# Adjacency masks split into a small row-mask buffer for the row maxima and transposed masks for the score tiles, with a new item schedule

A Trainium2 kernel in raw Bass, reviewed for correctness before it was run.

## The reference

~~~python
import numpy as np
import jax
import jax.numpy as jnp
def _softmax(x, axis=-1):
    return jax.nn.softmax(x, axis=axis)
def _gelu(x):
    return jax.nn.gelu(x, approximate=True)
def _silu(x):
    return jax.nn.silu(x)
def _sigmoid(x):
    return jax.nn.sigmoid(x)
def _layernorm(x, axis=-1, eps=1e-05):
    m = jnp.mean(x, axis=axis, keepdims=True)
    v = jnp.var(x, axis=axis, keepdims=True)
    return (x - m) / jnp.sqrt(v + eps)
def _scatter_add(tgt, idx, src, axis=0):
    return tgt.at[idx].add(src)
def _segment_sum(src, seg, n):
    return jax.ops.segment_sum(src, seg, n)
kernel_name = 'mk_adj_resnorm_d1_adj_r2_a34b3f'
def setup_inputs(seed: int=0):
    np.random.seed(seed)
    _w = jnp.asarray
    def _rec_inputs():
        import jax
        import jax.numpy as jnp
        _gk = jax.random.key(seed)
        x = -0.000929 + 1 * jax.random.normal(jax.random.fold_in(_gk, 1), (8, 1024, 128), jnp.float32)
        _a = jax.random.bernoulli(jax.random.fold_in(_gk, 2), 0.015625, (8, 1024, 1024))
        adj = _a.astype(jnp.int32)
        return (x, adj)
    x, adj = _rec_inputs()
    def _L0_gnn_setup():
        import jax, jax.numpy as jnp
        import numpy as np
        B, N, E, H = (2, 1024, 128, 4)
        DK = E // H
        key = jax.random.key(seed)
        ks = jax.random.split(key, 7)
        xav = lambda k, shape, fan_in, fan_out: jax.random.uniform(k, shape, minval=-1.0, maxval=1.0, dtype=jnp.float32) * np.sqrt(6.0 / (fan_in + fan_out))
        return {'node_embeddings': jax.random.normal(ks[0], (B, N, E), dtype=jnp.float32), 'adjacency_matrices': jax.random.randint(ks[1], (B, N, N), 0, 2, dtype=jnp.int32), 'Wq': xav(ks[2], (H, E, DK), E, DK), 'Wk': xav(ks[3], (H, E, DK), E, DK), 'Wv': xav(ks[4], (H, E, DK), E, DK), 'Wo': xav(ks[5], (E, E), E, E), 'bo': jnp.zeros((E,), dtype=jnp.float32)}
    _L0_gnn_all = _L0_gnn_setup()
    _L0_gnn_in = {k: v for k, v in _L0_gnn_all.items() if k in ('Wq', 'Wk', 'Wv', 'Wo', 'bo')}
    del _L0_gnn_all
    return {'x': x, 'adj': adj, 'L0_gnn_Wq': _L0_gnn_in['Wq'], 'L0_gnn_Wk': _L0_gnn_in['Wk'], 'L0_gnn_Wv': _L0_gnn_in['Wv'], 'L0_gnn_Wo': _L0_gnn_in['Wo'], 'L0_gnn_bo': _L0_gnn_in['bo']}
def reference(x, adj, L0_gnn_Wq, L0_gnn_Wk, L0_gnn_Wv, L0_gnn_Wo, L0_gnn_bo):
    import jax
    import jax.numpy as jnp
    def _L0_gnn_ref(node_embeddings, adjacency_matrices, Wq, Wk, Wv, Wo, bo):
        import jax, jax.numpy as jnp
        import numpy as np
        B, N, E, H = (2, 1024, 128, 4)
        DK = E // H
        Q = jnp.einsum('bnd,hde->bhne', node_embeddings, Wq)
        K = jnp.einsum('bnd,hde->bhne', node_embeddings, Wk)
        V = jnp.einsum('bnd,hde->bhne', node_embeddings, Wv)
        scale = 1.0 / np.sqrt(DK).astype(np.float32)
        scores = jnp.einsum('bhne,bhme->bhnm', Q, K) * scale
        mask = adjacency_matrices[:, None, :, :] > 0
        scores = jnp.where(mask, scores, -jnp.inf)
        attn = jax.nn.softmax(scores, axis=-1)
        heads = jnp.einsum('bhnm,bhme->bhne', attn, V)
        concat = heads.transpose(0, 2, 1, 3).reshape(node_embeddings.shape[0], node_embeddings.shape[1], E)
        return concat @ Wo.T + bo
    x = _layernorm(x + _L0_gnn_ref(x, adj, L0_gnn_Wq, L0_gnn_Wk, L0_gnn_Wv, L0_gnn_Wo, L0_gnn_bo), axis=-1)
    return x
_drawn_inputs = setup_inputs
def setup_inputs(seed=0):
    import zlib
    import numpy as np
    out = dict(_drawn_inputs(seed))
    spreads = {'L0_gnn_bo': (0.0, 0.1)}
    factors = {}
    for name, (base, spread) in spreads.items():
        noise = np.random.default_rng([zlib.crc32(name.encode()), seed]).standard_normal(out[name].shape)
        drawn = base * np.exp(spread * noise) if base else spread * noise
        out[name] = jnp.asarray(drawn.astype(out[name].dtype))
    for name, factor in factors.items():
        out[name] = (out[name] * factor).astype(out[name].dtype)
    return out
~~~

## The kernel before

This version passed the check below.

~~~python
from contextlib import ExitStack
import concourse.bass as bass
from concourse import mybir
F32 = mybir.dt.float32
F32R = mybir.dt.float32r
BF16 = mybir.dt.bfloat16
I32 = mybir.dt.int32
ALU = mybir.AluOpType
ACT = mybir.ActivationFunctionType
P = 128
MASKED = -1e30
LOWEST = -1e20
EPS = 1e-5
def build_kernel(nc, x, x_cols, adj, wq, wk, wv, wo_t, bo, out):
    B, N, E = x.shape
    H = wq.shape[1] // 32
    DK = E // H
    SCALE = float(DK) ** -0.5
    HALF = 512
    STEPS = B * N // HALF
    NB = HALF // P
    MT = N // P
    TILES = MT * H
    SUMMED = 4
    RING = 4
    SHIFT_ROW = 3 * DK
    STACK_DMAS = 3 * H * 2
    ADDS = (SUMMED - 1) * (MT // SUMMED)
    assert (E, H, DK, N) == (128, 4, 32, 1024)
    adj_blocks = adj.rearrange("b (t p) m -> (b t) p m", p=P)
    x_steps = x.rearrange("b (t c p) e -> (b t) p c e", p=P, c=NB)
    out_steps = out.rearrange("b (t c p) e -> (b t) p c e", p=P, c=NB)
    def order(s):
        after = {j: [] for j in range(TILES)}
        if s < STEPS - 1:
            for i, j in enumerate((0, 1, 3, 5, 8, 9, 12, 13, 16, 18, 20, 22)):
                after[j].append(("max", 1, 1 + i // H, i % H))
            after[24].append(("shift",))
            after[25].append(("copy", "shift"))
        if s % 2 == 0 and s < STEPS - 2:
            for kind, j in (("q", 6), ("k", 10), ("v", 14)):
                after[j].append((kind,))
                after[j + 1].append(("copy", kind))
                if kind != "v":
                    after[j + 1].append(("low", kind))
        if s < STEPS - 2:
            for h, j in enumerate((26, 28, 30, 31)):
                after[j].append(("max", 2, 0, h))
            after[0].append(("adj", 2))
            for c, j in enumerate((4, 13, 21, 29)):
                after[j].append(("mask", 2, c))
        for i in range(MT // SUMMED):
            for g in range(i * SUMMED + 1, i * SUMMED + SUMMED):
                after[H * g + H - 1].append(("add", g))
        after[26].append(("denoms", s, 0))
        if s >= 1:
            after[5].append(("drain", 0))
            after[9].append(("denoms", s - 1, 1))
            after[11].append(("drain", 1))
            for c, j in enumerate((12, 14, 17, 19)):
                after[j].append(("recip", c))
            after[20].append(("divide",))
            after[27].append(("project",))
            after[30].append(("pow",))
        if s >= 2:
            after[2].append(("norm", 2))
        items = []
        for j in range(TILES):
            items.append(("scores", j))
            if j % H == H - 1:
                g = j // H - 1
                if g >= 0:
                    items.append(("values", s, g))
                elif s >= 1:
                    items.append(("values", s - 1, MT - 1))
            items += after[j]
        return items
    JOBS = ("max", "shift", "q", "k", "v", "project")
    BEFORE = ([("adj", 1), ("q",), ("copy", "q"), ("k",), ("copy", "k"), ("low", "q"), ("low", "k"), ("v",), ("copy", "v")]
              + [("mask", 1, c) for c in range(NB)] + [("adj", 2)]
              + [("max", 1, c, h) for c in range(NB) for h in range(H)] + [("shift",), ("copy", "shift")]
              + [("mask", 2, c) for c in range(NB)] + [("max", 2, 0, h) for h in range(H)])
    AFTER = ([("values", STEPS - 1, MT - 1), ("drain", 0), ("norm", 2), ("denoms", STEPS - 1, 1), ("drain", 1)]
             + [("recip", c) for c in range(NB)] + [("divide",), ("project",), ("pow",), ("norm", 1)])
    def jobs_in(items):
        return sum(i[0] in JOBS for i in items)
    first_job = {-1: 0, 0: jobs_in(BEFORE)}
    for s in range(STEPS):
        first_job[s + 1] = first_job[s] + jobs_in(order(s))
    LOOP = 3
    PER = first_job[6] - first_job[2]
    assert PER == first_job[10] - first_job[6] == first_job[14] - first_job[10] and PER % 2 == 0
    with ExitStack() as ctx:
        def sb(name, shape, dt):
            return ctx.enter_context(nc.sbuf_tensor(name, shape, dt))
        def sem(name):
            return ctx.enter_context(nc.semaphore(name))
        ident = sb("ident", [P, P], F32)
        ident_bf = sb("ident_bf", [P, P], BF16)
        ones = sb("ones", [P, DK], F32)
        wq_sb = sb("wq_sb", [P, P], F32)
        wk_sb = sb("wk_sb", [P, P], F32)
        wv_sb = sb("wv_sb", [P, P], F32)
        wo_sb = sb("wo_sb", [P, P], F32)
        bo_sb = sb("bo_sb", [P, E], F32)
        minus_half = sb("minus_half", [P, NB], F32)
        adj_in = sb("adj_in", [P, 2, N], I32)
        mask = sb("mask", [P, 4, NB, N], BF16)
        x_t = sb("x_t", [P, N], F32)
        q_hi = sb("q_hi", [P, N], F32R)
        q_lo = sb("q_lo", [P, N], F32R)
        k_hi = sb("k_hi", [P, N], F32R)
        k_lo = sb("k_lo", [P, N], F32R)
        q_stack = [sb(f"q_stack{i}", [SHIFT_ROW + 1, 2, H, HALF], F32R) for i in range(2)]
        k_stack = [sb(f"k_stack{i}", [SHIFT_ROW + 1, H, N], F32R) for i in range(2)]
        values = [sb(f"values{i}", [P, MT, P], F32) for i in range(2)]
        masked_scores = sb("masked_scores", [P, 2, N], BF16)
        row_max = sb("row_max", [P, H, NB], F32)
        shift_t = sb("shift_t", [NB, H * P], F32R)
        probs = sb("probs", [P, RING, H, HALF], F32)
        prob_sums = sb("prob_sums", [P, MT // SUMMED, H, HALF], F32)
        heads_sum = sb("heads_sum", [P, HALF], F32)
        denoms = sb("denoms", [P, HALF], F32)
        recips = sb("recips", [P, HALF], F32)
        concat = sb("concat", [P, HALF], F32)
        x_res = sb("x_res", [P, NB, E], F32)
        res_bias = sb("res_bias", [P, NB, E], F32)
        y = sb("y", [P, NB, E], F32)
        stats = sb("stats", [P, NB, 6], F32)
        moments = sb("moments", [P, NB, 2], F32)
        var_eps = sb("var_eps", [P, NB], F32)
        rstd = sb("rstd", [P, NB], F32)
        y_norm = sb("y_norm", [P, 2, NB, E], F32)
        job = [ctx.enter_context(nc.psum_tensor(f"job{i}", [P, N], F32)) for i in range(2)]
        scores = [ctx.enter_context(nc.psum_tensor(f"scores{i}", [P, HALF], F32)) for i in range(2)]
        heads_acc = ctx.enter_context(nc.psum_tensor("heads_acc", [P, HALF], F32))
        denom_acc = ctx.enter_context(nc.psum_tensor("denom_acc", [P, HALF], F32))
        qk_weights_loaded = sem("qk_weights_loaded")
        weights_loaded = sem("weights_loaded")
        x_loaded = sem("x_loaded")
        res_loaded = sem("res_loaded")
        adj_loaded = [sem(f"adj_loaded{i}") for i in range(2)]
        stacks_loaded = sem("stacks_loaded")
        shift_loaded = sem("shift_loaded")
        stored = [sem(f"stored{i}") for i in range(2)]
        sums_added = sem("sums_added")
        denoms_done = sem("denoms_done")
        fills = sem("fills")
        consts = sem("consts")
        masks_made = sem("masks_made")
        job_full = [sem(f"job_full{i}") for i in range(2)]
        job_free = [sem(f"job_free{i}") for i in range(2)]
        scores_ready = sem("scores_ready")
        probs_ready = sem("probs_ready")
        values_done = sem("values_done")
        hi_ready = sem("hi_ready")
        v_ready = sem("v_ready")
        lo_ready = sem("lo_ready")
        shift_t_ready = sem("shift_t_ready")
        drained = sem("drained")
        recips_ready = sem("recips_ready")
        res_bias_ready = sem("res_bias_ready")
        concat_ready = sem("concat_ready")
        stats_ready = sem("stats_ready")
        moments_ready = sem("moments_ready")
        var_ready = sem("var_ready")
        rstd_ready = sem("rstd_ready")
        norm_ready = sem("norm_ready")
        waited = sem("waited")
        block = ctx.enter_context(nc.Block())
        def count(turn, s, per, more=0):
            n = max(per * s + more, 0)
            return n if isinstance(turn, int) else turn * (4 * per) + n
        def graphs(turn, s, per, more=0):
            n = max(per * (s // 2) + more, 0)
            return n if isinstance(turn, int) else turn * (2 * per) + n
        def settle(eng, turn):
            if not isinstance(turn, int):
                eng.sem_inc(waited, 1)
        def uses(turn, n):
            return n // 2 if isinstance(turn, int) else turn * (PER // 2) + n // 2
        def run(eng, part):
            def items(turn, s, listed):
                n, of = first_job[s], {}
                for item in listed:
                    if item[0] in JOBS:
                        of[item[0]] = n
                    part(turn, s, item, of[item[1]] if item[0] in ("copy", "low") else n)
                    n += item[0] in JOBS
            items(0, -1, BEFORE)
            for s in range(2):
                items(0, s, order(s))
            with eng.Fori(0, LOOP) as turn:
                for s in range(2, 6):
                    items(turn, s, order(s))
            for s in range(4 * LOOP + 2, STEPS):
                items(0, s, order(s))
            items(0, STEPS, AFTER)
        def fill_stack(eng, turn, s, which):
            to = s + 2 if s >= 0 else 0
            hi, lo = (q_hi, q_lo) if which == "q" else (k_hi, k_lo)
            eng.wait_ge(lo_ready, graphs(turn, to, 2, 1 if which == "q" else 2))
            settle(eng, turn)
            if s >= 1:
                eng.wait_ge(scores_ready, count(turn, s, TILES))
                settle(eng, turn)
            for h in range(H):
                for row, part in enumerate((hi, lo, hi) if which == "q" else (hi, hi, lo)):
                    src = part[DK * h:DK * h + DK, :].bitcast(F32)
                    if which == "q":
                        dst = q_stack[(to // 2) % 2][DK * row:DK * row + DK, :, h, :].bitcast(F32)
                        src = src.rearrange("p (t n) -> p t n", t=2)
                    else:
                        dst = k_stack[(to // 2) % 2][DK * row:DK * row + DK, h, :].bitcast(F32)
                    eng.dma_start(dst, src).then_inc(stacks_loaded, 16)
        @block.sync
        def _(sp):
            sp.dma_start(x_t[:], x_cols[0]).then_inc(x_loaded, 16)
            sp.dma_start(wq_sb[:], wq).then_inc(qk_weights_loaded, 16)
            sp.dma_start(wk_sb[:], wk).then_inc(qk_weights_loaded, 16)
            sp.dma_start(wv_sb[:], wv).then_inc(weights_loaded, 16)
            sp.dma_start(wo_sb[:], wo_t).then_inc(weights_loaded, 16)
            sp.dma_start(bo_sb[:], bo.partition_broadcast(P)).then_inc(weights_loaded, 16)
            def part(turn, s, item, n):
                if item == ("scores", 0) and s % 2 == 0 and s < STEPS - 2:
                    sp.wait_ge(v_ready, graphs(turn, s + 2, 1))
                    settle(sp, turn)
                    sp.dma_start(x_t[:], x_cols[graphs(turn, s + 2, 1)]).then_inc(x_loaded, 16)
                if item[0] == "low" and (item[1] == "q" or s >= 0):
                    fill_stack(sp, turn, s, item[1])
                if item[0] == "adj":
                    to = s + item[1]
                    for c in range(2):
                        if to > 0:
                            sp.wait_ge(masks_made, count(turn, to, NB, c - 1))
                            settle(sp, turn)
                        sp.dma_start(adj_in[:, c, :], adj_blocks[count(turn, to, NB, c)]).then_inc(adj_loaded[c], 16)
                if item[0] == "mask" and item[2] < 2:
                    to, c = s + item[1], item[2]
                    sp.wait_ge(masks_made, count(turn, to, NB, c + 1))
                    settle(sp, turn)
                    sp.dma_start(adj_in[:, c, :], adj_blocks[count(turn, to, NB, c + 2)]).then_inc(adj_loaded[c], 16)
                if item == ("copy", "shift"):
                    sp.wait_ge(shift_t_ready, count(turn, s + 1, 1, 1))
                    settle(sp, turn)
                    for c in range(NB):
                        dst = q_stack[((s + 1) // 2) % 2][SHIFT_ROW:SHIFT_ROW + 1, (s + 1) % 2, :, c * P:c * P + P]
                        sp.dma_start(dst.bitcast(F32), shift_t[c:c + 1, :].bitcast(F32)
                                     .rearrange("p (h n) -> p h n", h=H)).then_inc(shift_loaded, 16)
                if item == ("scores", 2):
                    sp.wait_ge(res_bias_ready, count(turn, s, 1))
                    settle(sp, turn)
                    sp.dma_start(x_res[:], x_steps[count(turn, s, 1)]).then_inc(res_loaded, 16)
                if item[0] == "norm":
                    d = item[1]
                    sp.wait_ge(norm_ready, count(turn, s - d, NB, NB))
                    k = (s - d) % 2
                    settle(sp, turn)
                    sp.dma_start(out_steps[count(turn, s - d, 1)], y_norm[:, k]).then_inc(stored[k], 16)
            run(sp, part)
            for k in range(2):
                sp.wait_ge(stored[k], 16 * STEPS // 2)
        @block.gpsimd
        def _(pool):
            for k, t in enumerate((ident, ident_bf)):
                nc.gpsimd.memset(t[:], 0.0).then_inc(consts, 1)
                pool.wait_ge(consts, 2 * k + 1)
                nc.gpsimd.affine_select(out=t[:], in_=t[:], compare_op=ALU.not_equal, fill=1.0, base=0,
                                        pattern=[[-1, P]], channel_multiplier=1).then_inc(consts, 1)
            def part(turn, s, item, n):
                if item[0] == "add":
                    g = item[1]
                    i, k = g // SUMMED, g % SUMMED
                    so_far = (SUMMED - 1) * i + k - 1
                    pool.wait_ge(probs_ready, count(turn, s, TILES, H * (g + 1)))
                    if k == 1:
                        pool.wait_ge(denoms_done, count(turn, s, 2, i - 1))
                        before = probs[:, (g - 1) % RING]
                    else:
                        pool.wait_ge(sums_added, count(turn, s, ADDS, so_far))
                        before = prob_sums[:, i]
                    nc.gpsimd.tensor_tensor(prob_sums[:, i].rearrange("p h n -> p (h n)"),
                                            before.rearrange("p h n -> p (h n)"),
                                            probs[:, g % RING].rearrange("p h n -> p (h n)"),
                                            ALU.add).then_inc(sums_added, 1)
                if item == ("drain", 0):
                    pool.wait_ge(res_loaded, count(turn, s, 16))
                    pool.wait_ge(weights_loaded, 48)
                    pool.wait_ge(moments_ready, count(turn, s - 1, NB))
                    nc.gpsimd.tensor_tensor(res_bias[:], x_res[:],
                                            bo_sb[:].unsqueeze(1).broadcast_to([P, NB, E]), ALU.add).then_inc(res_bias_ready, 1)
                if item[0] == "divide":
                    pool.wait_ge(recips_ready, count(turn, s, NB))
                    pool.wait_ge(drained, count(turn, s, 2))
                    nc.gpsimd.tensor_tensor(concat[:], heads_sum[:], recips[:], ALU.mult).then_inc(concat_ready, 1)
                if item[0] == "pow":
                    pool.wait_ge(moments_ready, count(turn, s, NB))
                    pool.wait_ge(norm_ready, count(turn, s - 1, NB))
                    settle(pool, turn)
                    nc.gpsimd.tensor_scalar(var_eps[:], moments[:, :, 1], EPS, None, ALU.add).then_inc(var_ready, 1)
                    pool.wait_ge(var_ready, count(turn, s, 1))
                    pool.wait_ge(fills, 4)
                    nc.gpsimd.tensor_tensor(rstd[:], var_eps[:], minus_half[:], ALU.pow).then_inc(rstd_ready, 1)
            run(pool, part)
        @block.tensor
        def _(pe):
            pe.wait_ge(qk_weights_loaded, 32)
            def part(turn, s, item, n):
                kind = item[0]
                if kind == "scores":
                    mt, h = item[1] // H, item[1] % H
                    par, half = (s // 2) % 2, s % 2
                    t = item[1]
                    if t == 0:
                        pe.wait_ge(shift_loaded, count(turn, s, 16 * NB, 16 * NB))
                    pe.wait_ge(probs_ready, count(turn, s, TILES, t - 1))
                    bank = scores[t % 2]
                    nc.tensor.matmul(bank[:], k_stack[par][:, h, mt * P:mt * P + P], q_stack[par][:, half, h, :],
                                     start=True, stop=False, skip_group_check=True)
                    for c in range(NB):
                        last = nc.tensor.matmul(bank[:, c * P:c * P + P], mask[:, s % 4, c, mt * P:mt * P + P],
                                                ident_bf[:], start=False, stop=(c == NB - 1), skip_group_check=True)
                    last.then_inc(scores_ready, 1)
                if kind == "values":
                    at, g = item[1], item[2]
                    d = at - s
                    pe.wait_ge(probs_ready, count(turn, s, TILES, d * TILES + H * (g + 1)))
                    if g == 0:
                        pe.wait_ge(drained, count(turn, s, 2, -1))
                        pe.wait_ge(v_ready, graphs(turn, s - s % 2, 1, 1))
                    for h in range(H):
                        last = nc.tensor.matmul(heads_acc[DK * h:DK * h + DK, :],
                                                values[(at // 2) % 2][:, g, DK * h:DK * h + DK], probs[:, g % RING, h, :],
                                                start=(g == 0), stop=(g == MT - 1))
                    last.then_inc(values_done, 1)
                if kind == "denoms":
                    at, i = item[1:]
                    pe.wait_ge(sums_added, count(turn, at, ADDS, (SUMMED - 1) * (i + 1)))
                    if i == 0:
                        pe.wait_ge(drained, count(turn, s, 2))
                    for h in range(H):
                        last = nc.tensor.matmul(denom_acc[DK * h:DK * h + DK, :], ones[:], prob_sums[:, i, h, :],
                                                start=(i == 0), stop=(i == MT // SUMMED - 1))
                    last.then_inc(denoms_done, 1)
                if kind not in JOBS:
                    return
                slot = n % 2
                pe.wait_ge(job_free[slot], uses(turn, n))
                if kind == "max":
                    c, h = item[2:]
                    nxt = s + item[1]
                    if (c, h) == (0, 0) and nxt % 2 == 0:
                        pe.wait_ge(stacks_loaded, graphs(turn, nxt, 16 * STACK_DMAS, 16 * STACK_DMAS))
                    q_t, k_t = q_stack[(nxt // 2) % 2], k_stack[(nxt // 2) % 2]
                    for i in range(2):
                        last = nc.tensor.matmul(job[slot][:, i * HALF:i * HALF + HALF],
                                                q_t[0:SHIFT_ROW, nxt % 2, h, c * P:c * P + P],
                                                k_t[0:SHIFT_ROW, h, i * HALF:i * HALF + HALF], start=True, stop=True)
                elif kind == "shift":
                    pe.wait_ge(job_free[1 - slot], uses(turn, n + 1))
                    for h in range(H):
                        last = nc.tensor.transpose(job[slot][0:NB, h * P:h * P + P], row_max[:, h, :], ident[:])
                elif kind in "qk":
                    if kind == "q":
                        pe.wait_ge(x_loaded, graphs(turn, s + 2 if s >= 0 else 0, 16, 16))
                    for i in range(2):
                        last = nc.tensor.matmul(job[slot][:, i * HALF:i * HALF + HALF], (wq_sb if kind == "q" else wk_sb)[:],
                                                x_t[:, i * HALF:i * HALF + HALF], start=True, stop=True)
                elif kind == "v":
                    if s == -1:
                        pe.wait_ge(weights_loaded, 48)
                        pe.wait_ge(fills, 4)
                        pe.wait_ge(consts, 4)
                    for t in range(MT):
                        last = nc.tensor.matmul(job[slot][:, t * P:t * P + P], x_t[:, t * P:t * P + P], wv_sb[:],
                                                start=True, stop=True)
                elif kind == "project":
                    pe.wait_ge(concat_ready, count(turn, s, 1))
                    for c in range(NB):
                        last = nc.tensor.matmul(job[slot][:, c * E:c * E + E], concat[:, c * P:c * P + P], wo_sb[:],
                                                start=True, stop=True)
                last.then_inc(job_full[slot], 1)
            run(pe, part)
        @block.scalar
        def _(act):
            def adds_before(turn, s, groups):
                more, g = divmod(groups, MT)
                i, k = divmod(g, SUMMED)
                return count(turn, s + more, ADDS, (SUMMED - 1) * i + (0 if k == 0 else max(k - 1, 1)))
            def part(turn, s, item, n):
                kind, slot = item[0], n % 2
                if kind == "scores":
                    t = item[1]
                    act.wait_ge(scores_ready, count(turn, s, TILES, t + 1))
                    if t % H == 0:
                        act.wait_ge(values_done, count(turn, s, MT, t // H - RING + 1))
                        act.wait_ge(sums_added, adds_before(turn, s, t // H - RING + 1))
                    nc.scalar.activation(probs[:, (t // H) % RING, t % H, :], scores[t % 2][:], ACT.Exp,
                                         scale=SCALE).then_inc(probs_ready, 1)
                if item == ("drain", 0):
                    act.wait_ge(values_done, count(turn, s, MT))
                    act.wait_ge(concat_ready, count(turn, s, 1, -1))
                    nc.scalar.copy(heads_sum[:], heads_acc[:]).then_inc(drained, 1)
                if item == ("drain", 1):
                    act.wait_ge(denoms_done, count(turn, s, 2))
                    act.wait_ge(recips_ready, count(turn, s - 1, NB))
                    nc.scalar.copy(denoms[:], denom_acc[:]).then_inc(drained, 1)
                if kind == "copy":
                    what = item[1]
                    act.wait_ge(job_full[slot], uses(turn, n + 2))
                    to = s + 2 if s >= 0 else 0
                    if what == "shift":
                        act.wait_ge(shift_loaded, count(turn, s + 1, 16 * NB))
                        nc.scalar.mul(shift_t[:], job[slot][0:NB, 0:H * P], -1.0).then_inc(shift_t_ready, 1)
                        act.wait_ge(shift_t_ready, count(turn, s + 1, 1, 1))
                        act.sem_inc(job_free[slot], 1)
                    elif what == "v":
                        if s >= 2:
                            act.wait_ge(values_done, count(turn, s, MT))
                        nc.scalar.copy(values[(to // 2) % 2][:].rearrange("p t e -> p (t e)"),
                                       job[slot][:]).then_inc(v_ready, 1)
                        act.wait_ge(v_ready, graphs(turn, to, 1, 1))
                        act.sem_inc(job_free[slot], 1)
                    else:
                        act.wait_ge(stacks_loaded, graphs(turn, to, 16 * STACK_DMAS))
                        nc.scalar.copy((q_hi if what == "q" else k_hi)[:], job[slot][:]).then_inc(hi_ready, 1)
                if item == ("low", "k") and s == -1:
                    fill_stack(act, turn, s, "k")
            run(act, part)
        @block.vector
        def _(dve):
            nc.vector.memset(ones[:], 1.0).then_inc(fills, 1)
            nc.vector.memset(minus_half[:], -0.5).then_inc(fills, 1)
            for i in range(2):
                nc.vector.memset(k_stack[i][SHIFT_ROW:SHIFT_ROW + 1].bitcast(F32), 1.0).then_inc(fills, 1)
            def part(turn, s, item, n):
                kind, slot = item[0], n % 2
                if kind in ("max", "project"):
                    dve.wait_ge(job_full[slot], uses(turn, n + 2))
                if kind == "max":
                    to, (c, h) = s + item[1], item[2:]
                    dve.wait_ge(masks_made, count(turn, to, NB, c + 1))
                    settle(dve, turn)
                    nc.vector.tensor_tensor_reduce(out=masked_scores[:, slot, :], in0=job[slot][:],
                                                   in1=mask[:, to % 4, c, :], scale=1.0, scalar=LOWEST,
                                                   op0=ALU.add, op1=ALU.max,
                                                   accum_out=row_max[:, h, c:c + 1]).then_inc(job_free[slot], 1)
                if kind == "low":
                    g_hi = graphs(turn, s + 2 if s >= 0 else 0, 2, 1 if item[1] == "q" else 2)
                    dve.wait_ge(hi_ready, g_hi)
                    hi, lo = (q_hi, q_lo) if item[1] == "q" else (k_hi, k_lo)
                    nc.vector.tensor_tensor(lo[:], job[slot][:], hi[:].bitcast(F32), ALU.subtract).then_inc(lo_ready, 1)
                    dve.wait_ge(lo_ready, g_hi)
                    dve.sem_inc(job_free[slot], 1)
                if kind == "recip":
                    c = item[1]
                    dve.wait_ge(drained, count(turn, s, 2))
                    if c == 0:
                        dve.wait_ge(concat_ready, count(turn, s, 1, -1))
                    nc.vector.reciprocal(recips[:, c * P:c * P + P], denoms[:, c * P:c * P + P]).then_inc(recips_ready, 1)
                if kind == "project":
                    dve.wait_ge(res_bias_ready, count(turn, s, 1))
                    nc.vector.tensor_tensor(y[:], job[slot][:, 0:NB * E].rearrange("p (c e) -> p c e", c=NB),
                                            res_bias[:], ALU.add).then_inc(job_free[slot], 1)
                    dve.wait_ge(job_free[slot], uses(turn, n + 2))
                    for c in range(NB):
                        nc.vector.bn_stats(stats[:, c, :], y[:, c, :]).then_inc(stats_ready, 1)
                    for c in range(NB):
                        dve.wait_ge(stats_ready, count(turn, s - 1, NB, c + 1))
                        settle(dve, turn)
                        nc.vector.bn_aggr(moments[:, c, :], stats[:, c, :]).then_inc(moments_ready, 1)
                if kind == "mask":
                    to, c = s + item[1], item[2]
                    dve.wait_ge(adj_loaded[c % 2], count(turn, to, 32, 16 * (c // 2 + 1)))
                    if to >= 4:
                        dve.wait_ge(scores_ready, count(turn, to - 3, TILES))
                    nc.vector.tensor_scalar(mask[:, to % 4, c, :], adj_in[:, c % 2, :], 0, MASKED,
                                            ALU.is_le, ALU.mult).then_inc(masks_made, 1)
                if kind == "norm":
                    d = item[1]
                    dve.wait_ge(rstd_ready, count(turn, s - d, 1, 1))
                    if s - d >= 2:
                        dve.wait_ge(stored[(s - d) % 2], stores(turn, s - d))
                    for c in range(NB):
                        nc.vector.tensor_scalar(y_norm[:, (s - d) % 2, c, :], y[:, c, :], moments[:, c, 0:1],
                                                rstd[:, c:c + 1], ALU.subtract, ALU.mult).then_inc(norm_ready, 1)
            def stores(turn, to):
                n = 16 * (to // 2)
                return n if isinstance(turn, int) else turn * 32 + n
            run(dve, part)
def kernel(x, adj, L0_gnn_Wq, L0_gnn_Wk, L0_gnn_Wv, L0_gnn_Wo, L0_gnn_bo):
    import numpy as np
    import concourse.bacc as bacc
    from concourse.bass_utils import run_bass_kernel_spmd
    def heads_last(w):
        return np.ascontiguousarray(np.transpose(np.asarray(w), (1, 0, 2)).reshape(w.shape[1], -1))
    arrays = {
        "x": np.ascontiguousarray(x),
        "x_cols": np.ascontiguousarray(np.transpose(np.asarray(x), (0, 2, 1))),
        "adj": np.ascontiguousarray(adj),
        "wq": heads_last(L0_gnn_Wq),
        "wk": heads_last(L0_gnn_Wk),
        "wv": heads_last(L0_gnn_Wv),
        "wo_t": np.ascontiguousarray(np.asarray(L0_gnn_Wo).T),
        "bo": np.ascontiguousarray(L0_gnn_bo),
    }
    nc = bacc.Bacc("TRN2", target_bir_lowering=False, num_devices=1)
    args = [nc.dram_tensor(name, a.shape, mybir.dt.from_np(a.dtype), kind="ExternalInput").ap()
            for name, a in arrays.items()]
    out = nc.dram_tensor("out", x.shape, F32, kind="ExternalOutput").ap()
    build_kernel(nc, *args, out)
    r = run_bass_kernel_spmd(nc, [arrays], core_ids=[0])
    return r.results[0]["out"]
~~~

## The change

The change replaces the four small mask matmuls per score tile with one 512-column matmul of a negated identity against a mask already laid out key-major. ScalarE builds that mask from a transposed copy of `adj` as `Relu(MASKED * adj - MASKED)`. The row-major mask is then needed only for the row maxima on VectorE, so it shrinks to two slots, `mask[:, c % 2, :]`, and is made block by block near its use. `MASKED` becomes -1e28, and SBUF for masks falls slightly.

~~~diff
--- before.py
+++ after.py
@@ -7,12 +7,12 @@
 I32 = mybir.dt.int32
 ALU = mybir.AluOpType
 ACT = mybir.ActivationFunctionType
 P = 128
-MASKED = -1e30
+MASKED = -1e28
 LOWEST = -1e20
 EPS = 1e-5
-def build_kernel(nc, x, x_cols, adj, wq, wk, wv, wo_t, bo, out):
+def build_kernel(nc, x, x_cols, adj, adj_cols, wq, wk, wv, wo_t, bo, out):
     B, N, E = x.shape
     H = wq.shape[1] // 32
     DK = E // H
     SCALE = float(DK) ** -0.5
@@ -25,10 +25,12 @@
     RING = 4
     SHIFT_ROW = 3 * DK
     STACK_DMAS = 3 * H * 2
     ADDS = (SUMMED - 1) * (MT // SUMMED)
+    PAIRS = MT // 2
     assert (E, H, DK, N) == (128, 4, 32, 1024)
     adj_blocks = adj.rearrange("b (t p) m -> (b t) p m", p=P)
+    adj_pairs = adj_cols.rearrange("b (i k p) (t q) -> b t i p k q", p=P, k=2, t=2)
     x_steps = x.rearrange("b (t c p) e -> (b t) p c e", p=P, c=NB)
     out_steps = out.rearrange("b (t c p) e -> (b t) p c e", p=P, c=NB)
     def order(s):
         after = {j: [] for j in range(TILES)}
@@ -45,11 +47,15 @@
                     after[j + 1].append(("low", kind))
         if s < STEPS - 2:
             for h, j in enumerate((26, 28, 30, 31)):
                 after[j].append(("max", 2, 0, h))
-            after[0].append(("adj", 2))
-            for c, j in enumerate((4, 13, 21, 29)):
-                after[j].append(("mask", 2, c))
+            after[24].append(("mask", 2, 0))
+        if s < STEPS - 1:
+            for c, j in enumerate((2, 10, 17)):
+                after[j].append(("mask", 1, 1 + c))
+            after[0].append(("adj_cols", 1))
+            for i, j in enumerate((3, 15, 19, 27)):
+                after[j].append(("mask_cols", 1, i))
         for i in range(MT // SUMMED):
             for g in range(i * SUMMED + 1, i * SUMMED + SUMMED):
                 after[H * g + H - 1].append(("add", g))
         after[26].append(("denoms", s, 0))
@@ -75,12 +81,13 @@
                     items.append(("values", s - 1, MT - 1))
             items += after[j]
         return items
     JOBS = ("max", "shift", "q", "k", "v", "project")
-    BEFORE = ([("adj", 1), ("q",), ("copy", "q"), ("k",), ("copy", "k"), ("low", "q"), ("low", "k"), ("v",), ("copy", "v")]
-              + [("mask", 1, c) for c in range(NB)] + [("adj", 2)]
-              + [("max", 1, c, h) for c in range(NB) for h in range(H)] + [("shift",), ("copy", "shift")]
-              + [("mask", 2, c) for c in range(NB)] + [("max", 2, 0, h) for h in range(H)])
+    BEFORE = ([("adj",), ("adj_cols", 1), ("q",), ("copy", "q"), ("k",), ("copy", "k"), ("low", "q"), ("low", "k"), ("v",), ("copy", "v")]
+              + [("mask", 1, 0)]
+              + [i for c in range(NB) for i in [("mask", 1 + (c + 1) // NB, (c + 1) % NB)] + [("max", 1, c, h) for h in range(H)]
+                 + [("mask_cols", 1, c)]]
+              + [("shift",), ("copy", "shift")] + [("max", 2, 0, h) for h in range(H)])
     AFTER = ([("values", STEPS - 1, MT - 1), ("drain", 0), ("norm", 2), ("denoms", STEPS - 1, 1), ("drain", 1)]
              + [("recip", c) for c in range(NB)] + [("divide",), ("project",), ("pow",), ("norm", 1)])
     def jobs_in(items):
         return sum(i[0] in JOBS for i in items)
@@ -95,18 +102,21 @@
             return ctx.enter_context(nc.sbuf_tensor(name, shape, dt))
         def sem(name):
             return ctx.enter_context(nc.semaphore(name))
         ident = sb("ident", [P, P], F32)
-        ident_bf = sb("ident_bf", [P, P], BF16)
+        minus_ident = sb("minus_ident", [P, P], BF16)
         ones = sb("ones", [P, DK], F32)
         wq_sb = sb("wq_sb", [P, P], F32)
         wk_sb = sb("wk_sb", [P, P], F32)
         wv_sb = sb("wv_sb", [P, P], F32)
         wo_sb = sb("wo_sb", [P, P], F32)
         bo_sb = sb("bo_sb", [P, E], F32)
         minus_half = sb("minus_half", [P, NB], F32)
         adj_in = sb("adj_in", [P, 2, N], I32)
-        mask = sb("mask", [P, 4, NB, N], BF16)
+        mask = sb("mask", [P, 2, N], BF16)
+        adj_cols_in = sb("adj_cols_in", [P, 2, 2, HALF], I32)
+        mask_cols = sb("mask_cols", [P, 2, MT, HALF], BF16)
+        minus_masked = sb("minus_masked", [P, 1], F32)
         x_t = sb("x_t", [P, N], F32)
         q_hi = sb("q_hi", [P, N], F32R)
         q_lo = sb("q_lo", [P, N], F32R)
         k_hi = sb("k_hi", [P, N], F32R)
@@ -139,16 +149,18 @@
         weights_loaded = sem("weights_loaded")
         x_loaded = sem("x_loaded")
         res_loaded = sem("res_loaded")
         adj_loaded = [sem(f"adj_loaded{i}") for i in range(2)]
+        adj_cols_loaded = [sem(f"adj_cols_loaded{i}") for i in range(2)]
         stacks_loaded = sem("stacks_loaded")
         shift_loaded = sem("shift_loaded")
         stored = [sem(f"stored{i}") for i in range(2)]
         sums_added = sem("sums_added")
         denoms_done = sem("denoms_done")
         fills = sem("fills")
         consts = sem("consts")
         masks_made = sem("masks_made")
+        mask_cols_made = sem("mask_cols_made")
         job_full = [sem(f"job_full{i}") for i in range(2)]
         job_free = [sem(f"job_free{i}") for i in range(2)]
         scores_ready = sem("scores_ready")
         probs_ready = sem("probs_ready")
@@ -228,19 +240,25 @@
                     sp.dma_start(x_t[:], x_cols[graphs(turn, s + 2, 1)]).then_inc(x_loaded, 16)
                 if item[0] == "low" and (item[1] == "q" or s >= 0):
                     fill_stack(sp, turn, s, item[1])
                 if item[0] == "adj":
+                    for c in range(2):
+                        sp.dma_start(adj_in[:, c, :], adj_blocks[c]).then_inc(adj_loaded[c], 16)
+                if item[0] == "mask":
+                    to, c = s + item[1], item[2]
+                    if to + (c + 2) // NB < STEPS:
+                        sp.wait_ge(masks_made, count(turn, to, NB, c + 1))
+                        settle(sp, turn)
+                        sp.dma_start(adj_in[:, c % 2, :],
+                                     adj_blocks[count(turn, to, NB, c + 2)]).then_inc(adj_loaded[c % 2], 16)
+                if item[0] == "adj_cols" or item[0] == "mask_cols" and item[2] < 2:
                     to = s + item[1]
-                    for c in range(2):
-                        if to > 0:
-                            sp.wait_ge(masks_made, count(turn, to, NB, c - 1))
+                    for i in (0, 1) if item[0] == "adj_cols" else (item[2] + 2,):
+                        if to > 0 or i >= 2:
+                            sp.wait_ge(mask_cols_made, count(turn, to, PAIRS, i - 1))
                             settle(sp, turn)
-                        sp.dma_start(adj_in[:, c, :], adj_blocks[count(turn, to, NB, c)]).then_inc(adj_loaded[c], 16)
-                if item[0] == "mask" and item[2] < 2:
-                    to, c = s + item[1], item[2]
-                    sp.wait_ge(masks_made, count(turn, to, NB, c + 1))
-                    settle(sp, turn)
-                    sp.dma_start(adj_in[:, c, :], adj_blocks[count(turn, to, NB, c + 2)]).then_inc(adj_loaded[c], 16)
+                        sp.dma_start(adj_cols_in[:, i % 2], adj_pairs[graphs(turn, to - to % 2, 1), to % 2, i]
+                                     ).then_inc(adj_cols_loaded[i % 2], 16)
                 if item == ("copy", "shift"):
                     sp.wait_ge(shift_t_ready, count(turn, s + 1, 1, 1))
                     settle(sp, turn)
                     for c in range(NB):
@@ -261,12 +279,12 @@
             for k in range(2):
                 sp.wait_ge(stored[k], 16 * STEPS // 2)
         @block.gpsimd
         def _(pool):
-            for k, t in enumerate((ident, ident_bf)):
+            for k, (t, diagonal) in enumerate(((ident, 1.0), (minus_ident, -1.0))):
                 nc.gpsimd.memset(t[:], 0.0).then_inc(consts, 1)
                 pool.wait_ge(consts, 2 * k + 1)
-                nc.gpsimd.affine_select(out=t[:], in_=t[:], compare_op=ALU.not_equal, fill=1.0, base=0,
+                nc.gpsimd.affine_select(out=t[:], in_=t[:], compare_op=ALU.not_equal, fill=diagonal, base=0,
                                         pattern=[[-1, P]], channel_multiplier=1).then_inc(consts, 1)
             def part(turn, s, item, n):
                 if item[0] == "add":
                     g = item[1]
@@ -298,9 +316,9 @@
                     pool.wait_ge(norm_ready, count(turn, s - 1, NB))
                     settle(pool, turn)
                     nc.gpsimd.tensor_scalar(var_eps[:], moments[:, :, 1], EPS, None, ALU.add).then_inc(var_ready, 1)
                     pool.wait_ge(var_ready, count(turn, s, 1))
-                    pool.wait_ge(fills, 4)
+                    pool.wait_ge(fills, 5)
                     nc.gpsimd.tensor_tensor(rstd[:], var_eps[:], minus_half[:], ALU.pow).then_inc(rstd_ready, 1)
             run(pool, part)
         @block.tensor
         def _(pe):
@@ -312,16 +330,15 @@
                     par, half = (s // 2) % 2, s % 2
                     t = item[1]
                     if t == 0:
                         pe.wait_ge(shift_loaded, count(turn, s, 16 * NB, 16 * NB))
+                        pe.wait_ge(mask_cols_made, count(turn, s, PAIRS, PAIRS))
                     pe.wait_ge(probs_ready, count(turn, s, TILES, t - 1))
                     bank = scores[t % 2]
                     nc.tensor.matmul(bank[:], k_stack[par][:, h, mt * P:mt * P + P], q_stack[par][:, half, h, :],
                                      start=True, stop=False, skip_group_check=True)
-                    for c in range(NB):
-                        last = nc.tensor.matmul(bank[:, c * P:c * P + P], mask[:, s % 4, c, mt * P:mt * P + P],
-                                                ident_bf[:], start=False, stop=(c == NB - 1), skip_group_check=True)
-                    last.then_inc(scores_ready, 1)
+                    nc.tensor.matmul(bank[:], minus_ident[:], mask_cols[:, s % 2, mt, :],
+                                     start=False, stop=True, skip_group_check=True).then_inc(scores_ready, 1)
                 if kind == "values":
                     at, g = item[1], item[2]
                     d = at - s
                     pe.wait_ge(probs_ready, count(turn, s, TILES, d * TILES + H * (g + 1)))
@@ -368,9 +385,9 @@
                                                 x_t[:, i * HALF:i * HALF + HALF], start=True, stop=True)
                 elif kind == "v":
                     if s == -1:
                         pe.wait_ge(weights_loaded, 48)
-                        pe.wait_ge(fills, 4)
+                        pe.wait_ge(fills, 5)
                         pe.wait_ge(consts, 4)
                     for t in range(MT):
                         last = nc.tensor.matmul(job[slot][:, t * P:t * P + P], x_t[:, t * P:t * P + P], wv_sb[:],
                                                 start=True, stop=True)
@@ -423,15 +440,22 @@
                         act.sem_inc(job_free[slot], 1)
                     else:
                         act.wait_ge(stacks_loaded, graphs(turn, to, 16 * STACK_DMAS))
                         nc.scalar.copy((q_hi if what == "q" else k_hi)[:], job[slot][:]).then_inc(hi_ready, 1)
+                if kind == "mask_cols":
+                    to, i = s + item[1], item[2]
+                    act.wait_ge(adj_cols_loaded[i % 2], count(turn, to, 32, 16 * (i // 2 + 1)))
+                    act.wait_ge(fills, 5)
+                    nc.scalar.activation(mask_cols[:, to % 2, 2 * i:2 * i + 2, :], adj_cols_in[:, i % 2], ACT.Relu,
+                                         scale=MASKED, bias=minus_masked[:]).then_inc(mask_cols_made, 1)
                 if item == ("low", "k") and s == -1:
                     fill_stack(act, turn, s, "k")
             run(act, part)
         @block.vector
         def _(dve):
             nc.vector.memset(ones[:], 1.0).then_inc(fills, 1)
             nc.vector.memset(minus_half[:], -0.5).then_inc(fills, 1)
+            nc.vector.memset(minus_masked[:], -MASKED).then_inc(fills, 1)
             for i in range(2):
                 nc.vector.memset(k_stack[i][SHIFT_ROW:SHIFT_ROW + 1].bitcast(F32), 1.0).then_inc(fills, 1)
             def part(turn, s, item, n):
                 kind, slot = item[0], n % 2
@@ -441,9 +465,9 @@
                     to, (c, h) = s + item[1], item[2:]
                     dve.wait_ge(masks_made, count(turn, to, NB, c + 1))
                     settle(dve, turn)
                     nc.vector.tensor_tensor_reduce(out=masked_scores[:, slot, :], in0=job[slot][:],
-                                                   in1=mask[:, to % 4, c, :], scale=1.0, scalar=LOWEST,
+                                                   in1=mask[:, c % 2, :], scale=1.0, scalar=LOWEST,
                                                    op0=ALU.add, op1=ALU.max,
                                                    accum_out=row_max[:, h, c:c + 1]).then_inc(job_free[slot], 1)
                 if kind == "low":
                     g_hi = graphs(turn, s + 2 if s >= 0 else 0, 2, 1 if item[1] == "q" else 2)
@@ -471,11 +495,9 @@
                         nc.vector.bn_aggr(moments[:, c, :], stats[:, c, :]).then_inc(moments_ready, 1)
                 if kind == "mask":
                     to, c = s + item[1], item[2]
                     dve.wait_ge(adj_loaded[c % 2], count(turn, to, 32, 16 * (c // 2 + 1)))
-                    if to >= 4:
-                        dve.wait_ge(scores_ready, count(turn, to - 3, TILES))
-                    nc.vector.tensor_scalar(mask[:, to % 4, c, :], adj_in[:, c % 2, :], 0, MASKED,
+                    nc.vector.tensor_scalar(mask[:, c % 2, :], adj_in[:, c % 2, :], 0, MASKED,
                                             ALU.is_le, ALU.mult).then_inc(masks_made, 1)
                 if kind == "norm":
                     d = item[1]
                     dve.wait_ge(rstd_ready, count(turn, s - d, 1, 1))
@@ -497,8 +519,9 @@
     arrays = {
         "x": np.ascontiguousarray(x),
         "x_cols": np.ascontiguousarray(np.transpose(np.asarray(x), (0, 2, 1))),
         "adj": np.ascontiguousarray(adj),
+        "adj_cols": np.ascontiguousarray(np.transpose(np.asarray(adj), (0, 2, 1))),
         "wq": heads_last(L0_gnn_Wq),
         "wk": heads_last(L0_gnn_Wk),
         "wv": heads_last(L0_gnn_Wv),
         "wo_t": np.ascontiguousarray(np.asarray(L0_gnn_Wo).T),
~~~

## The check

The check is the build for the chip, then a run in the instruction-level simulator with its race detector on. The run must end, and the outputs must be finite and agree with the reference within bounds. The ways it can end:

A. it passes
B. a data race: two accesses to the same memory (SBUF, PSUM or DRAM) that nothing orders, a PSUM bank conflict among them
C. a semaphore race: a wait that different increments can meet, or an increment or clear that is not ordered with a wait and can change what the wait sees
D. deadlock or hang: instructions wait on each other for ever, whether the build finds the cycle, the simulator stops, or the run times out
E. NaN or inf turns up in an output or on the way
F. wrong values: finite, but they differ from the reference by more than the check allows
G. a read of memory that was never written or still holds another tile's data, or an access out of bounds
H. the build refuses the kernel: no space, an operand or instruction that the hardware rules do not allow, or a check of the builder such as low-precision accumulation
I. the chip stops the program with an error

## The review, before the run

**Row masks against row maxima (least trusted).** VectorE writes `mask[:, c % 2, :]` in a `mask` item and reads it in a `max` item. The read waits on VectorE's own counter: `dve.wait_ge(masks_made, count(turn, to, NB, c + 1))`. Each `mask` item must therefore precede the `max` items of the same block in VectorE's program.

- `BEFORE` runs with s = -1. Its masks are (to 0, c 0..3) and then `("mask", 2, 0)`, which is (to 1, c 0). That makes 5 increments of `masks_made`. The preamble's last maxima, `("max", 2, 0, h)`, need 4·1 + 1 = 5, which is met.
- `order(0)` keeps the old `max` positions `(0, 1, 3, 5, 8, 9, ...)`. The item after tile 0 is `("max", 1, 1, 0)`, so to = 1 and c = 1, and the wait is for 4·1 + 2 = 6.
- The sixth increment comes from `("mask", 1, 1)`. The line `for c, j in enumerate((2, 10, 17))` with `("mask", 1, 1 + c)` places it after tile 2.
- `run` emits items in list order for every engine. VectorE therefore waits for 6 with `masks_made` at 5, and the only instruction that can raise it sits behind the wait in the same stream. The Trainium skill ("PSUM — Partial Sum Buffer") calls the VectorE queue strict FIFO, so nothing behind the wait can overtake it.

The same inversion recurs in each step. Block 2 has its first max at 8 and its mask at 10; block 3 has its first max at 16 and its mask at 17. Only block 0 of the next step is in order, with mask at 24 and max at 26. The old code made a whole step's masks one step earlier, so those `max` positions were safe there.

The other engines then drain. TensorE fills both job slots with the maxima after tiles 0 and 1, then stops at the max after tile 3 on `job_free`. ScalarE stops at tile 4 on `scores_ready`. SP stops at `("mask", 1, 1)`, waiting for `masks_made` 6.

**Preamble.** Each mask is issued one block ahead of its maxima. Mask c = 2 overwrites slot 0 after the four c = 0 maxima, on the same in-order engine. There is no cycle among SP, ScalarE and VectorE there.

**`adj_in`.** Block 4·to + c + 2 is loaded after `masks_made` reaches 4·to + c + 1, so the slot's reader is done. Only one DMA per `adj_loaded` semaphore is in flight. The guard `to + (c + 2) // NB < STEPS` ends the loads at block 63.

**`adj_cols_in`.** The load of pair i waits for `mask_cols_made` at 4·to + i - 1, which is the previous user of the slot. The thresholds 32·to + 16·(i // 2 + 1) match two loads per slot per step.

**`mask_cols`.** The write for step s + 1 starts after ScalarE has waited for `scores_ready` at 32·s + 4, so every reader in step s - 1 is done. TensorE waits for 4·s + 4 at tile 0.

**Layout.** Key m = 256·i + 128·k + p gives tile 2i + k, and the queries are t·512 + q. Both agree with the score tile.

**Numerics.** The Trainium skill ("ScalarE: Activation LUTs") gives `func(scale * in + bias)`. For adj 1 the sum is zero, and for adj 0 it is 1e28. Negated in PSUM, that makes Exp zero, and -1e28 is still below `LOWEST`.

**Initialisation and space.** `fills` has five increments and every wait asks for 5. `minus_ident` is covered by `consts` 4. The mask-related buffers use 28 KiB per partition in place of 32 KiB.

**Job parity.** The job items are unchanged, so `PER` and the slot alternation hold.

Chances: A 2%, B 2%, C 1%, D 92%, E 0.5%, F 1%, G 0.5%, H 1%, I 0%.

Forecast: D

## The result

The version failed with a data race.

~~~text
RaceCondition: Single-core race (core 0)
WRITE(mask) without proper synchronization with prior op READ(mask) which is DVE instruction #16, but this WRITE is only synchronized with DVE instructions through #13.
Prior Instruction I-4630 : DVE TENSOR_TENSOR_REDUCE_ADD_MAX wait:S[masks_made]>=1 out=[dt.bfloat16@masked_scores_set:[[2048, 128], [1, 1024]], dt.float32@row_max_set+12:[[16, 128], [1, 1]]] in=[dt.float32@job0_set:[[1024, 128], [1, 1024]], dt.bfloat16@mask_set:[[2048, 128], [1, 1024]], -100000000000000000000, 1] isa_opcode=174 verify=True op_name=TENSOR_TENSOR_REDUCE_ADD_MAX rd1_en=True subdim=0 shape=CustomDveShape.TTSS imm2=0.0 row=1 perf_max=0 stateful=False 
Current Instruction I-4632 : DVE TensorScalarPtr wait:S[adj_loaded0]>=32 out=[dt.bfloat16@mask_set:[[2048, 128], [1, 1024]]] in=[dt.int32@adj_in_set:[[2048, 128], [1, 1024]], 0, -10000000000000000000000000000] op0=AluOpType.is_le reverse0=False op1=AluOpType.mult reverse1=False apply_transpose=False is_tensor_scalar_addr=False is_scalar_tensor_tensor=False is_tensor_tensor_scan=False negate_second_output=False  update:S[masks_made]++1
~~~

## The repair

A later version passed the same check. Against the failing version:

~~~diff
--- before.py
+++ after.py
@@ -49,9 +49,10 @@
             for h, j in enumerate((26, 28, 30, 31)):
                 after[j].append(("max", 2, 0, h))
             after[24].append(("mask", 2, 0))
+            after[29].append(("mask", 2, 1))
         if s < STEPS - 1:
-            for c, j in enumerate((2, 10, 17)):
-                after[j].append(("mask", 1, 1 + c))
+            after[6].append(("mask", 1, 2))
+            after[15].append(("mask", 1, 3))
             after[0].append(("adj_cols", 1))
             for i, j in enumerate((3, 15, 19, 27)):
                 after[j].append(("mask_cols", 1, i))
@@ -86,7 +87,7 @@
               + [("mask", 1, 0)]
               + [i for c in range(NB) for i in [("mask", 1 + (c + 1) // NB, (c + 1) % NB)] + [("max", 1, c, h) for h in range(H)]
                  + [("mask_cols", 1, c)]]
-              + [("shift",), ("copy", "shift")] + [("max", 2, 0, h) for h in range(H)])
+              + [("shift",), ("copy", "shift")] + [("max", 2, 0, h) for h in range(H)] + [("mask", 2, 1)])
     AFTER = ([("values", STEPS - 1, MT - 1), ("drain", 0), ("norm", 2), ("denoms", STEPS - 1, 1), ("drain", 1)]
              + [("recip", c) for c in range(NB)] + [("divide",), ("project",), ("pow",), ("norm", 1)])
     def jobs_in(items):
@@ -112,7 +113,7 @@
         bo_sb = sb("bo_sb", [P, E], F32)
         minus_half = sb("minus_half", [P, NB], F32)
         adj_in = sb("adj_in", [P, 2, N], I32)
-        mask = sb("mask", [P, 2, N], BF16)
+        mask = sb("mask", [P, NB, N], BF16)
         adj_cols_in = sb("adj_cols_in", [P, 2, 2, HALF], I32)
         mask_cols = sb("mask_cols", [P, 2, MT, HALF], BF16)
         minus_masked = sb("minus_masked", [P, 1], F32)
@@ -466,7 +467,7 @@
                     dve.wait_ge(masks_made, count(turn, to, NB, c + 1))
                     settle(dve, turn)
                     nc.vector.tensor_tensor_reduce(out=masked_scores[:, slot, :], in0=job[slot][:],
-                                                   in1=mask[:, c % 2, :], scale=1.0, scalar=LOWEST,
+                                                   in1=mask[:, c, :], scale=1.0, scalar=LOWEST,
                                                    op0=ALU.add, op1=ALU.max,
                                                    accum_out=row_max[:, h, c:c + 1]).then_inc(job_free[slot], 1)
                 if kind == "low":
@@ -496,7 +497,7 @@
                 if kind == "mask":
                     to, c = s + item[1], item[2]
                     dve.wait_ge(adj_loaded[c % 2], count(turn, to, 32, 16 * (c // 2 + 1)))
-                    nc.vector.tensor_scalar(mask[:, c % 2, :], adj_in[:, c % 2, :], 0, MASKED,
+                    nc.vector.tensor_scalar(mask[:, c, :], adj_in[:, c % 2, :], 0, MASKED,
                                             ALU.is_le, ALU.mult).then_inc(masks_made, 1)
                 if kind == "norm":
                     d = item[1]
~~~

## Which parts matter

Each of these was run through the same check:

- only the part of the repair at lines 469 to 469 (from `in1=mask[:, c % 2, :], scale=1.0, scalar=LOWEST,`) of the failing version: was refused by the build ("IndexError: index 2 for dimension 1 is out of range [0, 2) for [128, 2, 1024]. Note bass does not support negative indexing. /   line 512, in _: run(dve, part) /   line 202, in run: items(0, -1, BEFORE)")
- only the part of the repair at lines 499 to 499 (from `nc.vector.tensor_scalar(mask[:, c % 2, :], adj_in[:, c % 2, :], 0, MAS`) of the failing version: was refused by the build ("IndexError: index 2 for dimension 1 is out of range [0, 2) for [128, 2, 1024]. Note bass does not support negative indexing. /   line 512, in _: run(dve, part) /   line 202, in run: items(0, -1, BEFORE)")
- the repair without its part at lines 52 to 54 (from `if s < STEPS - 1:`) of the failing version: failed with a data race ("RaceCondition: Single-core race (core 0) / WRITE(adj_in) without proper synchronization with prior op WRITE(adj_in) that updates adj_loaded1 to 64, but this WRITE only waited on adj_loaded1 >= 48. Both are SDMA packets (numbered per (queue, engine) ring, over the whole run, in the order their producers registered them): prior is packets on HWDGE queue of SP (qSPDynamicHW) engines 0,1,2,3,4,5,6,7,8,9,10,11,12,13,14,15 (#33 on engine 0); current is packets on HWDGE queue of SP (qSPDynamicHW) engines 0,1,2,3,4,5,6,7,8,9,10,11,12,13,14,15 (#38 on engine 0): ")
- the repair without its part at lines 89 to 89 (from `+ [("shift",), ("copy", "shift")] + [("max", 2, 0, h) for h in range(H`) of the failing version: deadlocked ("DeadlockException: Deadlock detected! / simulate(): machine quiescent with 27 timeline(s) still parked — deadlock: /   core 0 I-105: parked on SemWait { wait: SyncWait { sync_type: semaphore, id: 116, ant_name: Some("masks_made"), wait_mode: sem_ge_imm, wait_value: Some(7), wait_reg: None }, receive_overhead_ns: 0 }")
- the repair without its part at lines 115 to 115 (from `mask = sb("mask", [P, 2, N], BF16)`) of the failing version: was refused by the build ("IndexError: index 2 for dimension 1 is out of range [0, 2) for [128, 2, 1024]. Note bass does not support negative indexing. /   line 513, in _: run(dve, part) /   line 203, in run: items(0, -1, BEFORE)")
- only the part of the repair at lines 52 to 54 (from `if s < STEPS - 1:`) of the failing version: failed with a data race, as before

## Why

**The fault.** The change shrinks `mask` to two slots. VectorE now overwrites a slot right after reading it, and nothing orders the write with the end of the last of those reads.

**Decoding the message.**
- The read waits for `masks_made` >= 1. From `count(turn, to, NB, c + 1)` that is to = 0, c = 0.
- Its output is `row_max_set+12`. `row_max[:, h, c]` lies at 4h + c, so h = 3, c = 0: the last maximum of block 0.
- The write waits for `adj_loaded0` >= 32. From 32·to + 16·(c // 2 + 1) that is to = 0, c = 2, into `mask[:, 0, :]`.

In `BEFORE`, VectorE's stream is mask 0, mask 1, four maxima of block 0, mask 2. The named write directly follows the named read.

**What orders them.** The write waits only for its DMA. SP issued that DMA after `masks_made` >= 1, which proves that mask 0 was written, not that it was read.

The only other proof comes through the job slots. In `BEFORE`, q, k and v are jobs 0 to 2, so the block-0 maxima are jobs 3 to 6. VectorE's `job_full` wait for job 6 proves that TensorE saw job 4 freed. Nothing proves that jobs 5 and 6 have finished reading. Job 6 is the read in the message, and it uses `job0` as printed. How #13 and #16 map to lines is not counted out here.

**What removes it.** The cure is lines 115, 469 and 499: `[P, NB, N]` and `mask[:, c, :]` for both read and write. The first reuse is then `("mask", 2, 0)`, after the maxima of block 2 (jobs 11 to 14). The wait for job 14 proves job 12 finished, well past job 6. This is real ordering, not a silenced check.

The three lines belong together: 469 alone, 499 alone, and the repair without 115 were each refused with an IndexError.

**What the other lines do.** The schedule change at 52 to 54 alone left the race as before. Those lines and line 89 address a second fault, hidden behind the first. In `order(0)`, the maximum of block 1 sits after tile 0 and waits for `masks_made` 6. `BEFORE` makes 5, and the sixth comes from a mask item after tile 2, behind it in the same stream.

- Without line 89, VectorE's maximum after tile 0 again needs 6. The next mask item, `("mask", 1, 2)`, is after tile 6, and the run deadlocked. The printed wait for 7 equals SP's threshold at that item; the line does not name the engine.
- Without 52 to 54, block 1 of step 1 is masked both in `BEFORE` and after tile 2, so SP loads its successor twice. `adj_loaded1` reaches 64 with the first load, while masking that block proves only 48. That matches the printed `adj_in` race. It also shows the run getting past the original failure with four slots.

**Not settled.** No run has the three buffer lines without the schedule lines. By the arithmetic above it would deadlock (not run).

## On a chip

Whether the overwrite corrupts data on a chip is not settled by anything shown: the Trainium skill ("VectorE: DVE Perf Modes") says the per-op DRAIN does not make a same-engine read-after-write safe, but measures no write-after-read. The misordered mask items behind it rest on the code alone: an in-order VectorE stream would wait for ever for `masks_made` 6.

## The review in hindsight

The review stood at the faulty place and closed it with: "Mask c = 2 overwrites slot 0 after the four c = 0 maxima, on the same in-order engine." It assumed that program order on VectorE orders a write with earlier reads, and checked no semaphore for that pair.

The code hinted against this. VectorE waits on its own results elsewhere: `dve.wait_ge(lo_ready, g_hi)` before freeing a job slot, and `dve.wait_ge(job_free[slot], uses(turn, n + 2))` before `bn_stats`. Following `job_full` and `job_free` through jobs 3 to 6 would have shown the last two readers of slot 0 unproven at the write.

The deadlock it forecast is supported by its arithmetic (6 needed, 5 made, the sixth behind the wait). The run without line 89 deadlocked on the same semaphore. But that point comes in `order(0)`, and the race occurs earlier, in `BEFORE`. The review found a later fault and gave the first one 2%.

## What to carry to other kernels

When a buffer is cut to fewer slots, recheck every overwrite against its last reader, even when both are on one engine: under this race detector, program order did not count as ordering. Count through the semaphores how far back the engine's completed work is proven, here two jobs, and check that the last reader of the slot lies no later than that point. When items move in a static schedule, check, where one in-order engine both raises a counter and waits for it, that the item raising it precedes the item waiting for it, and that no item for the same block of the same step appears in both the preamble and the steps. Once one fault is found, still trace the code that runs before it.
